# A change to a kernel

A Trainium2 kernel in Tile for eight cores. Each change is traced through the code before it is run; then its result is given, and at the end why.

## The inputs

From the reference program:

~~~python
kernel_name = 'mk_conv_seq_d1_conv_nchw512_b19259'
_drawn_inputs = setup_float32
def setup_float32(seed: int = 0):
    np.random.seed(seed)
    _w = jnp.asarray
    def _rec_inputs():
        import jax
        import jax.numpy as jnp
        _gk = jax.random.key(0)
        x = 7.22e-05 + 1 * jax.random.normal(jax.random.fold_in(_gk, 1), (16, 512, 32, 32), jnp.float32)
        return x
    x = _rec_inputs()
    def _L0_conv_setup():
        import jax, jax.numpy as jnp
        import numpy as np
        C = 512
        NUM_HEADS = 8
        HEAD_DIM = C // NUM_HEADS
        GROUPS = 32
        EPS = 1e-05
        def _group_norm(x, w, b):
            N, Cc, H, W = x.shape
            xg = x.reshape(N, GROUPS, Cc // GROUPS, H, W)
            mean = xg.mean(axis=(2, 3, 4), keepdims=True)
            var = xg.var(axis=(2, 3, 4), keepdims=True)
            xg = (xg - mean) * jax.lax.rsqrt(var + EPS)
            return xg.reshape(N, Cc, H, W) * w[None, :, None, None] + b[None, :, None, None]
        key = jax.random.key(0)
        ks = jax.random.split(key, 7)
        N, H, W = (16, 32, 32)
        x = jax.random.normal(ks[0], (N, C, H, W), dtype=jnp.float32)
        norm_w = jax.random.normal(ks[1], (C,), dtype=jnp.float32) * 0.02 + 1.0
        norm_b = jax.random.normal(ks[2], (C,), dtype=jnp.float32) * 0.02
        qkv_w = jax.random.normal(ks[3], (3 * C, C), dtype=jnp.float32) * (1.0 / np.sqrt(C))
        qkv_b = jax.random.normal(ks[4], (3 * C,), dtype=jnp.float32) * 0.02
        proj_w = jax.random.normal(ks[5], (C, C), dtype=jnp.float32) * (1.0 / np.sqrt(C))
        proj_b = jax.random.normal(ks[6], (C,), dtype=jnp.float32) * 0.02
        return {'x': x, 'norm_w': norm_w, 'norm_b': norm_b, 'qkv_w': qkv_w, 'qkv_b': qkv_b, 'proj_w': proj_w, 'proj_b': proj_b}
    _L0_conv_all = _L0_conv_setup()
    _L0_conv_in = {k: v for k, v in _L0_conv_all.items() if k in ('norm_w', 'norm_b', 'qkv_w', 'qkv_b', 'proj_w', 'proj_b', )}
    del _L0_conv_all
    return {
        "x": x,
        "L0_conv_norm_w": _L0_conv_in["norm_w"],
        "L0_conv_norm_b": _L0_conv_in["norm_b"],
        "L0_conv_qkv_w": _L0_conv_in["qkv_w"],
        "L0_conv_qkv_b": _L0_conv_in["qkv_b"],
        "L0_conv_proj_w": _L0_conv_in["proj_w"],
        "L0_conv_proj_b": _L0_conv_in["proj_b"],
    }
def setup_float32(seed=0):
    import zlib
    import numpy as np
    out = dict(_drawn_inputs(seed))
    spreads = {}
    factors = {'L0_conv_norm_w': 8.0,
     'L0_conv_qkv_b': 2.894,
     'L0_conv_proj_b': 21.776,
     'L0_conv_norm_b': 2.891}
    for name, (base, spread) in spreads.items():
        noise = np.random.default_rng([zlib.crc32(name.encode()), seed]).standard_normal(out[name].shape)
        drawn = base * np.exp(spread * noise) if base else spread * noise
        out[name] = jnp.asarray(drawn.astype(out[name].dtype))
    for name, factor in factors.items():
        out[name] = (out[name] * factor).astype(out[name].dtype)
    return out
def setup_inputs():
    return {k: jnp.asarray(v).astype(jnp.bfloat16) for k, v in setup_float32(0).items()}
~~~

## The kernel

This version passes the check below.

~~~python
import numpy as np
import concourse.bass as bass
from concourse import mybir
from concourse.libnrt import (
    PhysicalAddress,
    get_dma_mask_from_physical,
    logical_to_physical_core_id,
)
F16 = mybir.dt.float16
BF16 = mybir.dt.bfloat16
F32 = mybir.dt.float32
AF = mybir.ActivationFunctionType
ALU = mybir.AluOpType
AX = mybir.AxisListType
ENG = mybir.EngineType
NB = 2
C = 512
S = 1024
CHUNKS = {0: ((0, 512), (512, 512)), 1: ((0, 512), (512, 256), (768, 256))}
XCH = 256
NP = 4
NT = 8
LAG = 6
EPS = 1e-5
def input_shard_spec():
    return {"x": (("core_a", "core_b", "hbm"), None, None, None)}
def _constants():
    t = np.zeros((128, 128 + 128 + 4), np.float32)
    t[:, :128] = np.eye(128)
    for p in range(128):
        g = p // 16
        t[p, 128 + g * 16:128 + (g + 1) * 16] = 1.0 / 16.0
    for p in range(128):
        if p % 64 < 4:
            t[p, 256 + p % 64] = 1.0
    return t
class _Kernel:
    def __init__(self, tc, ins, outs):
        self.tc, self.nc = tc, tc.nc
        self.ins = ins
        self.out = outs[0][:, :, :, :].rearrange("n c h w -> n c (h w)")
    def setup(self, stack):
        tc, nc, ins = self.tc, self.nc, self.ins
        pool = stack.enter_context(tc.sbuf_pool(name="main", bufs=1))
        self.pool = pool
        self.ps_s = stack.enter_context(tc.psum_pool(name="ps_s", bufs=2))
        self.ps_r = stack.enter_context(tc.psum_pool(name="ps_r", bufs=4))
        self.raw = stack.enter_context(tc.sbuf_pool(name="raw", bufs=1))
        x = ins["x"][:, :, :, :].rearrange("n (t p) h w -> n p t (h w)", p=128)
        self.xb = [pool.tile([128, 4, S], BF16, name=f"xb{b}") for b in range(NB)]
        self.h = [pool.tile([128, 4, S], F16, name=f"h{b}") for b in range(NB)]
        self.wqkv = pool.tile([128, 4, 3 * C], F16, name="wqkv")
        self.wproj = pool.tile([128, 4, C], F16, name="wproj")
        self.q = [[pool.tile([128, S], F16, name=f"q{b}{p}") for p in range(NP)] for b in range(NB)]
        self.k = [[pool.tile([128, S], F16, name=f"k{b}{p}") for p in range(NP)] for b in range(NB)]
        self.v = [pool.tile([128, NT, 8, 65], F16, name=f"v{b}") for b in range(NB)]
        self.recv = [pool.tile([128, 7, 4 * XCH], BF16, name=f"recv{i}") for i in range(2)]
        self.nx = 0
        tab = pool.tile([128, 260], BF16, name="tab")
        nc.scalar.dma_start(out=tab[:], in_=nc.inline_tensor(_constants().astype(mybir.dt.np(BF16)), name="tab_const")[:, :])
        for t in range(4):
            nc.sync.dma_start(out=self.xb[0][:, t, :], in_=x[0, :, t, :])
        rows = pool.tile([24, 128], BF16, name="rows")
        for i, (nm, n) in enumerate((("L0_conv_norm_w", 4), ("L0_conv_norm_b", 4), ("L0_conv_proj_b", 4), ("L0_conv_qkv_b", 12))):
            nc.gpsimd.dma_start(out=rows[4 * i:4 * i + n, :], in_=ins[nm][:].rearrange("(t p) -> t p", p=128))
        wr = self.wr = self.raw.tile([128, 12, C], BF16, name="wr")
        wp = self.wp = self.raw.tile([128, 4, C], BF16, name="wp")
        wsrc = ins["L0_conv_qkv_w"][:, :].rearrange("(t p) c -> p t c", p=128)
        for sl in (slice(0, 8, 4), slice(8, 12), slice(1, 8, 4), slice(2, 8, 4), slice(3, 8, 4)):
            nc.sync.dma_start(out=wr[:, sl, :], in_=wsrc[:, sl, :])
        for t in range(0, 4, 2):
            nc.sync.dma_start(out=self.xb[1][:, t:t + 2, :], in_=x[1, :, t:t + 2, :])
        nc.sync.dma_start(out=wp[:], in_=ins["L0_conv_proj_w"][:, :].rearrange("(t p) c -> p t c", p=128))
        self.ident_b = tab[:, 0:128]
        self.ident_h = pool.tile([128, 128], F16, name="ident_h")
        self.gmat = pool.tile([128, 128], F32, name="gmat")
        self.ones = pool.tile([128, 128], BF16, name="ones")
        self.mask = pool.tile([128, 4], F32, name="mask")
        self.mt = [pool.tile([128, 128], BF16, name=f"mt{i}") for i in range(2)]
        self.nh = pool.tile([128, 4], F32, name="nh")
        warm = pool.tile([128, 1], F32, name="warm")
        self.scr = self.raw.tile([128, S], BF16, name="scr")
        self.vec = pool.tile([128, 24], F32, name="vec")
        self.qb8 = pool.tile([128, 4], F32, name="qb8")
        self.bv = pool.tile([128, 4], F16, name="bv")
        self.pbias = pool.tile([128, 4], F32, name="pbias")
        with tc.manual_schedule(engines={ENG.PE, ENG.DVE, ENG.Activation, ENG.Pool}):
            nc.gpsimd.memset(self.nh[:], -0.5)
            nc.scalar.activation(warm[:], self.nh[:, 0:1], AF.Exp)
            nc.gpsimd.memset(self.ones[:], 1.0)
            for i in range(2):
                nc.gpsimd.memset(self.mt[i][:], 0.0)
                nc.gpsimd.memset(self.v[i][:, :, :, 64:65], 1.0)
            nc.gpsimd.tensor_copy(self.gmat[:], tab[:, 128:256])
            nc.gpsimd.tensor_copy(self.mask[:], tab[:, 256:260])
            nc.gpsimd.tensor_copy(self.ident_h[:], tab[:, :128])
            self.begin_stats(0)
            self.act_stat(0, 1, 0), self.act_stat(0, 1, 1)
            self.bn(0, 0, 0), self.bn(0, 0, 1), self.bn_end(0, 0)
            self.bn(0, 2, 0), self.bn(0, 2, 1), self.bn_end(0, 2)
            vp = self.ps_r.tile([128, 24], BF16, name="vp", tag="r")
            nc.tensor.transpose(vp[:], rows[:], self.ident_b[:24, :24])
            nc.vector.tensor_copy(self.vec[:], vp[:])
            self.bn_neg(0, 1)
            self.bn(0, 3, 0), self.bn(0, 3, 1), self.bn_end(0, 3)
            self.wt(wr, 0, self.wqkv), self.wt(wr, 4, self.wqkv)
            self.group(0)
            self.group2(0)
            self.group3(0)
            for t, eng in ((0, nc.vector), (2, nc.scalar), (1, nc.vector), (3, nc.vector)):
                self.hnorm(0, t, eng)
            nc.vector.tensor_scalar(self.qb8[:], self.vec[:, 12:16], 0.125, None, op0=ALU.mult)
        self.ptp = stack.enter_context(tc.sbuf_pool(name="ptp", bufs=2))
        self.wk = stack.enter_context(tc.sbuf_pool(name="wk", bufs=2))
    def wt(self, src, o, dst):
        nc = self.nc
        pw = self.ps_r.tile([128, 4, 128], BF16, name="pw", tag="r")
        for t in range(4):
            nc.tensor.transpose(pw[:, t, :], src[:, o, t * 128:(t + 1) * 128], self.ident_b)
        nc.scalar.copy(dst[:, :, o * 128:(o + 1) * 128], pw[:])
    def f_pbias(self):
        nc = self.nc
        nc.vector.tensor_copy(self.bv[:], self.vec[:, 20:24])
        pb = self.ps_r.tile([128, 4], F32, name="pb", tag="r")
        for o in range(4):
            for t in range(4):
                nc.tensor.matmul(pb[:, o:o + 1], lhsT=self.wproj[:, t, o * 128:(o + 1) * 128], rhs=self.bv[:, t:t + 1], start=(t == 0), stop=(t == 3))
        nc.vector.tensor_tensor(self.pbias[:], pb[:], self.vec[:, 8:12], op=ALU.add)
    def begin_stats(self, b):
        pool = self.pool
        if b == 0:
            self.st, self.mv, self.gs, self.var, self.rs, self.sc, self.sh = ({} for _ in range(7))
        self.st[b] = pool.tile([128, 4, 2, 6], F32, name=f"st{b}")
        self.mv[b] = pool.tile([128, 4, 3], F32, name=f"mv{b}")
        self.gs[b] = pool.tile([128, 4, 3], F32, name=f"gs{b}")
        for nm, dst in (("var", self.var), ("rs", self.rs), ("sc", self.sc), ("sh", self.sh)):
            dst[b] = pool.tile([128, 4], F32, name=f"{nm}{b}")
    def bn(self, b, t, i):
        self.nc.vector.bn_stats(self.st[b][:, t, i, :], self.xb[b][:, t, i * 512:(i + 1) * 512])
    def act_stat(self, b, t, i):
        func, scale = ((AF.Identity, 1.0 / S), (AF.Square, 1.0 / 32.0))[i]
        self.nc.scalar.activation(self.scr[:], self.xb[b][:, t, :], func, scale=scale, accum_out=self.mv[b][:, t, i:i + 1])
    def bn_end(self, b, t):
        nc, mv = self.nc, self.mv[b]
        nc.vector.bn_aggr(mv[:, t, 0:2], self.st[b][:, t, :, :])
        nc.vector.scalar_tensor_tensor(mv[:, t, 1:2], mv[:, t, 0:1], mv[:, t, 0:1], mv[:, t, 1:2], op0=ALU.mult, op1=ALU.add)
        self.bn_neg(b, t)
    def bn_neg(self, b, t):
        mv = self.mv[b]
        self.nc.vector.tensor_scalar(mv[:, t, 2:3], mv[:, t, 0:1], -1.0, None, op0=ALU.mult)
    def group(self, b):
        gp = self.ps_r.tile([128, 12], F32, name="gp", tag="r")
        self.nc.tensor.matmul(gp[:], lhsT=self.gmat[:], rhs=self.mv[b][:].rearrange("p t k -> p (t k)"), start=True, stop=True)
        self.gp = gp
    def group2(self, b):
        nc, gs, var = self.nc, self.gs[b], self.var[b]
        nc.vector.tensor_copy(gs[:].rearrange("p t k -> p (t k)"), self.gp[:])
        for t in range(4):
            nc.vector.scalar_tensor_tensor(var[:, t:t + 1], gs[:, t, 0:1], gs[:, t, 2:3], gs[:, t, 1:2], op0=ALU.mult, op1=ALU.add)
        nc.vector.tensor_scalar(var[:], var[:], 0.0, EPS, op0=ALU.max, op1=ALU.add)
        nc.gpsimd.tensor_tensor(self.rs[b][:], var[:], self.nh[:], op=ALU.pow)
    def group3(self, b):
        nc, gs, sc, sh = self.nc, self.gs[b], self.sc[b], self.sh[b]
        nc.vector.tensor_tensor(sc[:], self.rs[b][:], self.vec[:, 0:4], op=ALU.mult)
        nc.vector.tensor_tensor(sh[:], gs[:, :, 0], sc[:], op=ALU.mult)
        nc.vector.tensor_tensor(sh[:], self.vec[:, 4:8], sh[:], op=ALU.subtract)
    def hnorm(self, b, t, eng):
        sc, sh = self.sc[b][:, t:t + 1], self.sh[b][:, t:t + 1]
        if eng is self.nc.scalar:
            eng.activation(self.h[b][:, t, :], self.xb[b][:, t, :], AF.Identity, scale=sc, bias=sh)
        else:
            eng.tensor_scalar(self.h[b][:, t, :], self.xb[b][:, t, :], sc, sh, op0=ALU.mult, op1=ALU.add)
    def f_qk(self, kind, b, p, half):
        nc = self.nc
        ps = self.ps_r.tile([128, 512], F32, name="ps_qk", tag="r")
        o = p if kind == "q" else 4 + p
        sl = slice(half * 512, half * 512 + 512)
        for t in range(4):
            nc.tensor.matmul(ps[:], lhsT=self.wqkv[:, t, o * 128:(o + 1) * 128], rhs=self.h[b][:, t, sl], start=(t == 0), stop=(t == 3))
        if kind == "q":
            nc.scalar.activation(self.q[b][p][:, sl], ps[:], AF.Identity, bias=self.qb8[:, p:p + 1], scale=0.125)
        else:
            nc.scalar.copy(self.k[b][p][:, sl], ps[:])
    def f_v(self, b, tt):
        nc = self.nc
        ps = self.ps_r.tile([128, 512], F32, name="ps_v", tag="r")
        for t in range(4):
            nc.tensor.matmul(ps[:], lhsT=self.h[b][:, t, tt * 128:(tt + 1) * 128], rhs=self.wqkv[:, t, 1024:1536], start=(t == 0), stop=(t == 3))
        nc.scalar.copy(self.v[b][:, tt, :, 0:64], ps[:].rearrange("p (h d) -> p h d", d=64))
    def f_mt(self, j):
        nc = self.nc
        nt = self.jobs[j][3]
        ps = self.ps_r.tile([128, 128], F32, name="ps_mt", tag="r")
        nc.tensor.matmul(ps[:], lhsT=self.mt[j % 2][:], rhs=self.ident_b, start=True, stop=True)
        ms = self.wk.tile([128, 128], BF16, name="ms")
        nc.scalar.copy(ms[:], ps[:])
        r = self.wk.tile([128, 4, 128], BF16, name="rrow", bufs=3)
        for i in range(nt):
            nc.vector.tensor_scalar(r[:, i, :], ms[:], self.mask[:, i:i + 1], None, op0=ALU.mult)
        self.r[j] = r
    def f_pv(self, j, hd):
        nc = self.nc
        b, c, p, nt, _ = self.jobs[j]
        pt = self.pt[j][hd]
        ps = self.ps_r.tile([128, 4, 65], F32, name="ps_pv", tag="r")
        for i in range(nt):
            for t in range(NT):
                nc.tensor.matmul(ps[:, i, :], lhsT=pt[:, t, i * 128:(i + 1) * 128], rhs=self.v[b][:, t, 2 * p + hd, :], start=(t == 0), stop=(t == NT - 1))
        rc = self.wk.tile([128, 4], F32, name=f"rc{hd}")
        nc.vector.reciprocal(rc[:, :nt], ps[:, :nt, 64])
        if hd == 0:
            self.on[j] = self.wk.tile([128, 4, 128], F16, name="on")
        nc.vector.tensor_tensor(self.on[j][:, :nt, hd * 64:hd * 64 + 64], ps[:, :nt, 0:64], rc[:, :nt].unsqueeze(2).to_broadcast([128, nt, 64]), op=ALU.mult)
    def f_ot(self, j):
        nc = self.nc
        b, c, p, nt, _ = self.jobs[j]
        w = nt * 128
        if p == 0:
            self.ot[b, c] = self.wk.tile([128, 4, 512], F16, name="ot")
        ps = self.ps_r.tile([128, 512], F16, name="ps_ot", tag="r")
        for i in range(nt):
            nc.tensor.transpose(ps[:, i * 128:(i + 1) * 128], self.on[j][:, i, :], self.ident_h[:])
        nc.scalar.copy(self.ot[b, c][:, p, :w], ps[:, :w])
    def f_proj(self, b, c, o):
        nc = self.nc
        c0, w = CHUNKS[b][c]
        if o == 0:
            self.y[b, c] = [self.wk.tile([128, 4, XCH], BF16, name="y", bufs=3) for _ in range(w // XCH)]
        ps = self.ps_r.tile([128, 512], F32, name="ps_y", tag="r")
        for p in range(4):
            nc.tensor.matmul(ps[:, :w], lhsT=self.wproj[:, p, o * 128:(o + 1) * 128], rhs=self.ot[b, c][:, p, :w], start=(p == 0), stop=(p == 3))
        for e, y in enumerate(self.y[b, c]):
            sl = slice(e * XCH, (e + 1) * XCH)
            nc.vector.scalar_tensor_tensor(y[:, o, :], ps[:, sl], self.pbias[:, o:o + 1], self.xb[b][:, o, c0 + e * XCH:c0 + (e + 1) * XCH], op0=ALU.add, op1=ALU.add)
        if o == 3:
            for e, y in enumerate(self.y[b, c]):
                self.exchange(b, c0 + e * XCH, y)
    def f_last_a(self, b, c, p):
        nc = self.nc
        c0, w = CHUNKS[b][c]
        if p == 0:
            self.acc = [self.ps_s.tile([128, S], F32, name="ps_s", tag="s") for _ in range(2)]
        for o in range(4):
            nc.tensor.matmul(self.acc[o // 2][:, (o % 2) * 512:(o % 2) * 512 + w], lhsT=self.wproj[:, p, o * 128:(o + 1) * 128], rhs=self.ot[b, c][:, p, :w], start=(p == 0), stop=(p == 3))
    def f_last_b(self, b, c):
        nc = self.nc
        c0, w = CHUNKS[b][c]
        y = self.wk.tile([128, 4, XCH], BF16, name="y", bufs=3)
        for o in range(4):
            nc.vector.scalar_tensor_tensor(y[:, o, :], self.acc[o // 2][:, (o % 2) * 512:(o % 2) * 512 + w], self.pbias[:, o:o + 1], self.xb[b][:, o, c0:c0 + w], op0=ALU.add, op1=ALU.add)
        self.exchange(b, c0, y)
    def exchange(self, b, s0, y):
        tc, nc = self.tc, self.nc
        recv = self.recv[self.nx % 2]
        self.nx += 1
        view = lambda n: self.out[n, :, s0:s0 + XCH].rearrange("(t p) s -> p t s", p=128)
        with tc.collective(replica_groups=[list(range(8))], shared_outs=[recv[:]], sems=7, alternate_barrier_sems=True) as cc:
            for arm in tc.SwitchCoreId([ENG.Pool, ENG.SP], n=128):
                rank = arm.logical % 8
                base = arm.logical - rank
                phys = lambda r: logical_to_physical_core_id(base + r, 0)
                mask = lambda r: get_dma_mask_from_physical(phys(r), phys(0))
                if rank == 0:
                    cc.wait_entry_barrier(synchronizes=[recv[:]])
                    nc.sync.dma_start(out=view(b), in_=y[:])
                    for r in range(1, 8):
                        cc.wait_inc(cc.sems[r - 1], bin(mask(r)).count("1"), acquire=[recv[:, r - 1, :]])
                        nc.sync.dma_start(out=view(2 * r + b), in_=recv[:, r - 1, :].rearrange("p (t s) -> p t s", t=4))
                else:
                    dst = PhysicalAddress.from_phys(phys(0), node_id=0)
                    cc.remote_dma(
                        recv[:, rank - 1, :],
                        y[:].rearrange("p t s -> p (t s)"),
                        remote_sem=cc.sems[rank - 1],
                        pid=dst.pnc,
                        routing_id=dst.rid,
                        dma_engine_mask=mask(rank),
                    )
    def step(self, n):
        nc = self.nc
        nsteps = len(self.steps)
        s_units, t_units = ([], []), ([], [])
        after = []
        if n < nsteps:
            j, i = self.steps[n]
            b, c, p, nt, s0 = self.jobs[j]
            q, k = self.q[b][p], self.k[b][p]
            for hd in range(2):
                r = slice(hd * 64, hd * 64 + 64)
                ps = self.ps_s.tile([128, S], F32, name="ps_s", tag="s")
                for half in range(2):
                    s_units[hd].append(lambda ps=ps, r=r, half=half: nc.tensor.matmul(
                        ps[:, half * 512:half * 512 + 512],
                        lhsT=q[r, s0 + i * 128:s0 + i * 128 + 128],
                        rhs=k[r, half * 512:half * 512 + 512], start=True, stop=True))
                after.append(lambda ps=ps, hd=hd: nc.vector.tensor_reduce(
                    self.mt[j % 2][:, hd * 64 + i:hd * 64 + i + 1], ps[:], axis=AX.X, op=ALU.max, negate=True))
        m = n - LAG
        exps = []
        if 0 <= m < nsteps:
            jt, it = self.steps[m]
            bt, ct, p_t, nt_t, st = self.jobs[jt]
            w = nt_t * 128
            per = 512 // w
            if it == 0:
                self.pt[jt] = [self.ptp.tile([128, NT, w], BF16, name=f"pt{hd}") for hd in range(2)]
            qt, kt = self.q[bt][p_t], self.k[bt][p_t]
            rr = self.r[jt]
            for u, hd in ((0, 1), (0, 0), (1, 1), (1, 0)):
                t0 = (2 * it + u) * per
                r = slice(hd * 64, hd * 64 + 64)
                ps = self.ps_r.tile([128, per, w], F32, name="ps_t", tag="r")
                for e in range(per):
                    t = t0 + e
                    t_units[hd].append(lambda ps=ps, r=r, t=t, e=e: nc.tensor.matmul(
                        ps[:, e, :], lhsT=kt[r, t * 128:(t + 1) * 128], rhs=qt[r, st:st + w], start=True, stop=False))
                    t_units[hd].append(lambda ps=ps, r=r, e=e, nt_t=nt_t: nc.tensor.matmul(
                        ps[:, e, :], lhsT=self.ones[r, :], rhs=rr[r, :nt_t, :].rearrange("p a b -> p (a b)"), start=False, stop=True))
                exps.append(lambda ps=ps, t0=t0, hd=hd: nc.scalar.activation(self.pt[jt][hd][:, t0:t0 + per, :], ps[:], AF.Exp))
        lane0 = s_units[0] + t_units[0]
        lane1 = t_units[1] + s_units[1]
        for a in range(max(len(lane0), len(lane1))):
            for lane in (lane0, lane1):
                if a < len(lane):
                    lane[a]()
        for f in after:
            f()
        for f in exps:
            f()
    def run(self):
        tc, nc = self.tc, self.nc
        self.jobs = [(b, c, p, CHUNKS[b][c][1] // 128, CHUNKS[b][c][0]) for b in range(NB) for c in range(len(CHUNKS[b])) for p in range(NP)]
        self.steps = [(j, i) for j, job in enumerate(self.jobs) for i in range(job[3])]
        first = {}
        for n, (j, i) in enumerate(self.steps):
            first.setdefault(j, n)
        nj = len(self.jobs)
        self.r, self.pt, self.on, self.ot, self.y = {}, {}, {}, {}, {}
        tasks = []
        QK, PV, OT, MT = 1060, 265, 66, 60
        add = lambda lo, hi, ns, f: tasks.append((lo, hi, len(tasks), ns, f))
        wr, wp = self.wr, self.wp
        X = 21
        for o in (8, 9, 10, 11):
            add(0, 1, 264, lambda o=o: self.wt(wr, o, self.wqkv))
        for p in range(1, 4):
            for o in (p, 4 + p):
                add(0, 4 * p - 3, 264, lambda o=o: self.wt(wr, o, self.wqkv))
        for o in range(4):
            add(7 + o, 7 + o, 264, lambda o=o: self.wt(wp, o, self.wproj))
        add(12, 12, 100, self.f_pbias)
        for j, (b, c, p, nt, s0) in enumerate(self.jobs):
            need = first[j] - (2 if j else 1)
            lo = -1 if b == 0 else X
            if c == 0:
                for kind, half in (("q", 0), ("k", 0), ("k", 1)):
                    add(lo, need, QK, lambda kind=kind, b=b, p=p, half=half: self.f_qk(kind, b, p, half))
            elif c == 1:
                add(lo, need, QK, lambda b=b, p=p: self.f_qk("q", b, p, 1))
            if c == 0 and p == 0:
                for t in range(NT):
                    add(lo if b else 0, first[j] + 4 + LAG - 1 - (NT - t) // 2, QK, lambda b=b, t=t: self.f_v(b, t))
            e = first[j] + nt
            add(e, e, MT, lambda j=j: self.f_mt(j))
            e += LAG
            add(e, e, PV * nt, lambda j=j: self.f_pv(j, 0))
            e += nt // 4
            add(e, e, PV * nt, lambda j=j: self.f_pv(j, 1))
            add(e + 1, e + 1, OT * nt, lambda j=j: self.f_ot(j))
            if j >= nj - NP:
                add(e + 1, e + 2, 132 * 4, lambda b=b, c=c, p=p: self.f_last_a(b, c, p))
                if p == NP - 1:
                    add(e + 1, e + 2, 0, lambda b=b, c=c: self.f_last_b(b, c))
            elif p == NP - 1:
                for o in range(4):
                    add(e + 2 + o, e + 4 + o, 264 * nt, lambda b=b, c=c, o=o: self.f_proj(b, c, o))
        self.begin_stats(1)
        for t in range(2):
            add(8 + 3 * t, 8 + 3 * t, 0, lambda t=t: self.bn(1, t, 0))
            add(10 + 3 * t, 10 + 3 * t, 0, lambda t=t: (self.bn(1, t, 1), self.bn_end(1, t)))
            for i in range(2):
                add(8 + 3 * t + 2 * i, 8 + 3 * t + 2 * i, 0, lambda t=t, i=i: self.act_stat(1, 2 + t, i))
        add(15, 15, 0, lambda: [self.bn_neg(1, t) for t in (2, 3)])
        add(16, 16, 0, lambda: self.group(1))
        add(17, 17, 0, lambda: self.group2(1))
        add(18, 18, 0, lambda: self.group3(1))
        for t in range(4):
            add(18, 18, 0, lambda t=t: self.hnorm(1, t, nc.gpsimd))
        last = max(t[1] for t in tasks)
        pending = sorted(tasks, key=lambda t: (t[1], t[2]))
        with tc.manual_schedule(engines={ENG.PE, ENG.DVE, ENG.Activation, ENG.Pool}):
            for n in range(-1, last + 1):
                if n >= 0:
                    self.step(n)
                spent, rest = 0, []
                budget = 1900 if n < LAG else 1600
                for t in pending:
                    lo, hi, _, ns, f = t
                    if lo <= n and (hi <= n or (spent + ns <= budget and n >= 0)):
                        f()
                        spent += ns
                    else:
                        rest.append(t)
                pending = rest
        assert not pending
def kernel(tc, ins, outs):
    from contextlib import ExitStack
    with ExitStack() as stack:
        kern = _Kernel(tc, ins, outs)
        kern.setup(stack)
        kern.run()
~~~

## The check

Each version is built for the chip and then run in the instruction-level simulator with its race detector on. The run must end, and the outputs must be finite and agree with the reference within bounds. A version can fail by a data race, a semaphore race, a deadlock, NaN or inf, wrong values, a read of memory that it has not written, or a refusal by the build. The simulator fills memory that was never written with NaN and refuses most reads of bytes that still belong to an earlier tile. Tile gives a tile its slot at its first write; tiles of one tag take their slots in the order in which the code first writes them, while other ready work may be reordered; a deadlock over slots is found when the kernel is built. The race detector takes semaphore waits and drains, with what follows from them, as order. Queue order serves between TensorE's matmuls and transposes, except in the row-tile case below; on another engine it does not order a compute instruction's write after an earlier compute instruction's read, whatever the distance. It also counts as data races, when nothing orders them, two engines on one PSUM bank and 32-partition quadrant, reads included; two matmuls from different row tiles of one tiling mode into one bank and quadrant; and two Pool instructions in which different Q7 cores both read or both write the same 16 partitions, the cores being counted from each operand's start partition. A wait on an engine's compute instruction covers its earlier compute instructions. Most reads of SBUF or PSUM bytes last written under another tensor's name are refused, padding included.

## Change 1, to the kernel above

~~~diff
--- before.py
+++ after.py
@@ -18,9 +18,9 @@
 S = 1024
 CHUNKS = {0: ((0, 512), (512, 512)), 1: ((0, 512), (512, 256), (768, 256))}
 XCH = 256
-NP = 4
+NQ = 2
 NT = 8
-LAG = 6
+LAG = 10
 EPS = 1e-5
 def input_shard_spec():
     return {"x": (("core_a", "core_b", "hbm"), None, None, None)}
@@ -31,8 +31,8 @@
         g = p // 16
         t[p, 128 + g * 16:128 + (g + 1) * 16] = 1.0 / 16.0
     for p in range(128):
-        if p % 64 < 4:
-            t[p, 256 + p % 64] = 1.0
+        if p % 32 < 4:
+            t[p, 256 + p % 32] = 1.0
     return t
 class _Kernel:
     def __init__(self, tc, ins, outs):
@@ -43,44 +43,52 @@
         tc, nc, ins = self.tc, self.nc, self.ins
         pool = stack.enter_context(tc.sbuf_pool(name="main", bufs=1))
         self.pool = pool
-        self.ps_s = stack.enter_context(tc.psum_pool(name="ps_s", bufs=2))
+        self.ps_s = stack.enter_context(tc.psum_pool(name="ps_s", bufs=4))
         self.ps_r = stack.enter_context(tc.psum_pool(name="ps_r", bufs=4))
-        self.raw = stack.enter_context(tc.sbuf_pool(name="raw", bufs=1))
+        self.ptp = stack.enter_context(tc.sbuf_pool(name="ptp", bufs=2))
+        self.wk = stack.enter_context(tc.sbuf_pool(name="wk", bufs=2))
         x = ins["x"][:, :, :, :].rearrange("n (t p) h w -> n p t (h w)", p=128)
         self.xb = [pool.tile([128, 4, S], BF16, name=f"xb{b}") for b in range(NB)]
-        self.h = [pool.tile([128, 4, S], F16, name=f"h{b}") for b in range(NB)]
+        h = pool.tile([128, 4, S], F16, name="h")
+        self.h = [h, h]
         self.wqkv = pool.tile([128, 4, 3 * C], F16, name="wqkv")
         self.wproj = pool.tile([128, 4, C], F16, name="wproj")
-        self.q = [[pool.tile([128, S], F16, name=f"q{b}{p}") for p in range(NP)] for b in range(NB)]
-        self.k = [[pool.tile([128, S], F16, name=f"k{b}{p}") for p in range(NP)] for b in range(NB)]
+        self.q = [[pool.tile([128, S], F16, name=f"q{b}{p}") for p in range(4)] for b in range(NB)]
+        self.k = [[pool.tile([128, S], F16, name=f"k{b}{p}") for p in range(4)] for b in range(NB)]
         self.v = [pool.tile([128, NT, 8, 65], F16, name=f"v{b}") for b in range(NB)]
-        self.recv = [pool.tile([128, 7, 4 * XCH], BF16, name=f"recv{i}") for i in range(2)]
-        self.nx = 0
+        self.recv = pool.tile([128, 7, 4 * XCH], BF16, name="recv")
         tab = pool.tile([128, 260], BF16, name="tab")
         nc.scalar.dma_start(out=tab[:], in_=nc.inline_tensor(_constants().astype(mybir.dt.np(BF16)), name="tab_const")[:, :])
         for t in range(4):
             nc.sync.dma_start(out=self.xb[0][:, t, :], in_=x[0, :, t, :])
-        rows = pool.tile([24, 128], BF16, name="rows")
-        for i, (nm, n) in enumerate((("L0_conv_norm_w", 4), ("L0_conv_norm_b", 4), ("L0_conv_proj_b", 4), ("L0_conv_qkv_b", 12))):
-            nc.gpsimd.dma_start(out=rows[4 * i:4 * i + n, :], in_=ins[nm][:].rearrange("(t p) -> t p", p=128))
-        wr = self.wr = self.raw.tile([128, 12, C], BF16, name="wr")
-        wp = self.wp = self.raw.tile([128, 4, C], BF16, name="wp")
+        rows = pool.tile([20, 128], BF16, name="rows")
+        for i, (nm, s0) in enumerate((("L0_conv_norm_w", 0), ("L0_conv_norm_b", 0), ("L0_conv_proj_b", 0), (None, 0), ("L0_conv_qkv_b", 2 * C))):
+            if nm:
+                nc.gpsimd.dma_start(out=rows[4 * i:4 * i + 4, :], in_=ins[nm][s0:s0 + C].rearrange("(t p) -> t p", p=128))
+        qb = ins["L0_conv_qkv_b"][0:C].rearrange("(q g a d) -> q a g d", q=2, g=4, a=2)
+        for Q in range(NQ):
+            nc.gpsimd.dma_start(out=rows[12 + 2 * Q:14 + 2 * Q, :].rearrange("a (g d) -> a g d", g=4), in_=qb[Q])
+        wr = self.wr = self.ptp.tile([128, NT, 512], BF16, name="wr", tag="pt2")
+        wv = self.wv = self.ptp.tile([128, NT, 512], BF16, name="wv", tag="pt3")
         wsrc = ins["L0_conv_qkv_w"][:, :].rearrange("(t p) c -> p t c", p=128)
-        for sl in (slice(0, 8, 4), slice(8, 12), slice(1, 8, 4), slice(2, 8, 4), slice(3, 8, 4)):
-            nc.sync.dma_start(out=wr[:, sl, :], in_=wsrc[:, sl, :])
+        for a in (0, 4):
+            nc.sync.dma_start(out=wr[:, a:a + 2, :], in_=wsrc[:, a:a + 2, :])
+        nc.sync.dma_start(out=wv[:, 0:4, :], in_=wsrc[:, 8:12, :])
+        for a in (2, 6):
+            nc.sync.dma_start(out=wr[:, a:a + 2, :], in_=wsrc[:, a:a + 2, :])
         for t in range(0, 4, 2):
             nc.sync.dma_start(out=self.xb[1][:, t:t + 2, :], in_=x[1, :, t:t + 2, :])
-        nc.sync.dma_start(out=wp[:], in_=ins["L0_conv_proj_w"][:, :].rearrange("(t p) c -> p t c", p=128))
+        nc.sync.dma_start(out=wv[:, 4:8, :], in_=ins["L0_conv_proj_w"][:, :].rearrange("(t p) c -> p t c", p=128))
         self.ident_b = tab[:, 0:128]
         self.ident_h = pool.tile([128, 128], F16, name="ident_h")
         self.gmat = pool.tile([128, 128], F32, name="gmat")
         self.ones = pool.tile([128, 128], BF16, name="ones")
         self.mask = pool.tile([128, 4], F32, name="mask")
-        self.mt = [pool.tile([128, 128], BF16, name=f"mt{i}") for i in range(2)]
+        self.mt = [pool.tile([128, 2, 4, 4], BF16, name=f"mt{i}") for i in range(2)]
         self.nh = pool.tile([128, 4], F32, name="nh")
         warm = pool.tile([128, 1], F32, name="warm")
-        self.scr = self.raw.tile([128, S], BF16, name="scr")
-        self.vec = pool.tile([128, 24], F32, name="vec")
+        self.scr = pool.tile([128, S], BF16, name="scr")
+        self.vec = pool.tile([128, 20], F32, name="vec")
         self.qb8 = pool.tile([128, 4], F32, name="qb8")
         self.bv = pool.tile([128, 4], F16, name="bv")
         self.pbias = pool.tile([128, 4], F32, name="pbias")
@@ -98,29 +106,37 @@
             self.act_stat(0, 1, 0), self.act_stat(0, 1, 1)
             self.bn(0, 0, 0), self.bn(0, 0, 1), self.bn_end(0, 0)
             self.bn(0, 2, 0), self.bn(0, 2, 1), self.bn_end(0, 2)
-            vp = self.ps_r.tile([128, 24], BF16, name="vp", tag="r")
-            nc.tensor.transpose(vp[:], rows[:], self.ident_b[:24, :24])
+            vp = self.ps_r.tile([128, 20], BF16, name="vp", tag="r")
+            nc.tensor.transpose(vp[:], rows[:], self.ident_b[:20, :20])
             nc.vector.tensor_copy(self.vec[:], vp[:])
             self.bn_neg(0, 1)
             self.bn(0, 3, 0), self.bn(0, 3, 1), self.bn_end(0, 3)
-            self.wt(wr, 0, self.wqkv), self.wt(wr, 4, self.wqkv)
+            for o in (0, 1, 4, 5):
+                self.wt_qk(o)
             self.group(0)
             self.group2(0)
             self.group3(0)
-            for t, eng in ((0, nc.vector), (2, nc.scalar), (1, nc.vector), (3, nc.vector)):
+            for t, eng in ((2, nc.gpsimd), (0, nc.vector), (1, nc.vector), (3, nc.vector)):
                 self.hnorm(0, t, eng)
             nc.vector.tensor_scalar(self.qb8[:], self.vec[:, 12:16], 0.125, None, op0=ALU.mult)
-        self.ptp = stack.enter_context(tc.sbuf_pool(name="ptp", bufs=2))
-        self.wk = stack.enter_context(tc.sbuf_pool(name="wk", bufs=2))
-    def wt(self, src, o, dst):
+    def wt(self, o, src, dst):
         nc = self.nc
         pw = self.ps_r.tile([128, 4, 128], BF16, name="pw", tag="r")
         for t in range(4):
-            nc.tensor.transpose(pw[:, t, :], src[:, o, t * 128:(t + 1) * 128], self.ident_b)
+            nc.tensor.transpose(pw[:, t, :], src[:, t * 128:(t + 1) * 128], self.ident_b)
         nc.scalar.copy(dst[:, :, o * 128:(o + 1) * 128], pw[:])
+    def wt_qk(self, o):
+        nc = self.nc
+        pw = self.ps_r.tile([128, 4, 2, 2, 32], BF16, name="pw", tag="r")
+        for t in range(4):
+            nc.tensor.transpose(pw[:, t].rearrange("p h a d -> p (h a d)"), self.wr[:, o, t * 128:(t + 1) * 128], self.ident_b)
+        c0 = (o // 2) * 256 + (o % 2) * 64
+        for a in range(2):
+            dst = self.wqkv[:, :, c0 + a * 128:c0 + a * 128 + 64].rearrange("p t (h d) -> p t h d", d=32)
+            nc.scalar.copy(dst, pw[:, :, :, a, :])
     def f_pbias(self):
         nc = self.nc
-        nc.vector.tensor_copy(self.bv[:], self.vec[:, 20:24])
+        nc.vector.tensor_copy(self.bv[:], self.vec[:, 16:20])
         pb = self.ps_r.tile([128, 4], F32, name="pb", tag="r")
         for o in range(4):
             for t in range(4):
@@ -151,10 +167,9 @@
     def group(self, b):
         gp = self.ps_r.tile([128, 12], F32, name="gp", tag="r")
         self.nc.tensor.matmul(gp[:], lhsT=self.gmat[:], rhs=self.mv[b][:].rearrange("p t k -> p (t k)"), start=True, stop=True)
-        self.gp = gp
+        self.nc.vector.tensor_copy(self.gs[b][:].rearrange("p t k -> p (t k)"), gp[:])
     def group2(self, b):
         nc, gs, var = self.nc, self.gs[b], self.var[b]
-        nc.vector.tensor_copy(gs[:].rearrange("p t k -> p (t k)"), self.gp[:])
         for t in range(4):
             nc.vector.scalar_tensor_tensor(var[:, t:t + 1], gs[:, t, 0:1], gs[:, t, 2:3], gs[:, t, 1:2], op0=ALU.mult, op1=ALU.add)
         nc.vector.tensor_scalar(var[:], var[:], 0.0, EPS, op0=ALU.max, op1=ALU.add)
@@ -191,36 +206,37 @@
         nc = self.nc
         nt = self.jobs[j][3]
         ps = self.ps_r.tile([128, 128], F32, name="ps_mt", tag="r")
-        nc.tensor.matmul(ps[:], lhsT=self.mt[j % 2][:], rhs=self.ident_b, start=True, stop=True)
+        nc.tensor.matmul(ps[:], lhsT=self.mtw[j][:], rhs=self.ident_b, start=True, stop=True)
         ms = self.wk.tile([128, 128], BF16, name="ms")
         nc.scalar.copy(ms[:], ps[:])
         r = self.wk.tile([128, 4, 128], BF16, name="rrow", bufs=3)
         for i in range(nt):
             nc.vector.tensor_scalar(r[:, i, :], ms[:], self.mask[:, i:i + 1], None, op0=ALU.mult)
         self.r[j] = r
-    def f_pv(self, j, hd):
-        nc = self.nc
-        b, c, p, nt, _ = self.jobs[j]
-        pt = self.pt[j][hd]
+    def f_pv(self, j, g):
+        nc = self.nc
+        b, c, Q, nt, _ = self.jobs[j]
+        pt = self.pt[j][g]
         ps = self.ps_r.tile([128, 4, 65], F32, name="ps_pv", tag="r")
         for i in range(nt):
             for t in range(NT):
-                nc.tensor.matmul(ps[:, i, :], lhsT=pt[:, t, i * 128:(i + 1) * 128], rhs=self.v[b][:, t, 2 * p + hd, :], start=(t == 0), stop=(t == NT - 1))
-        rc = self.wk.tile([128, 4], F32, name=f"rc{hd}")
+                nc.tensor.matmul(ps[:, i, :], lhsT=pt[:, t, i * 128:(i + 1) * 128], rhs=self.v[b][:, t, 4 * Q + g, :], start=(t == 0), stop=(t == NT - 1))
+        rc = self.wk.tile([128, 4], F32, name=f"rc{g % 2}")
         nc.vector.reciprocal(rc[:, :nt], ps[:, :nt, 64])
-        if hd == 0:
-            self.on[j] = self.wk.tile([128, 4, 128], F16, name="on")
-        nc.vector.tensor_tensor(self.on[j][:, :nt, hd * 64:hd * 64 + 64], ps[:, :nt, 0:64], rc[:, :nt].unsqueeze(2).to_broadcast([128, nt, 64]), op=ALU.mult)
-    def f_ot(self, j):
-        nc = self.nc
-        b, c, p, nt, _ = self.jobs[j]
+        e = g // 2
+        if g % 2 == 0:
+            self.on[j, e] = self.wk.tile([128, 4, 128], F16, name="on")
+        nc.vector.tensor_tensor(self.on[j, e][:, :nt, (g % 2) * 64:(g % 2) * 64 + 64], ps[:, :nt, 0:64], rc[:, :nt].unsqueeze(2).to_broadcast([128, nt, 64]), op=ALU.mult)
+    def f_ot(self, j, e):
+        nc = self.nc
+        b, c, Q, nt, _ = self.jobs[j]
         w = nt * 128
-        if p == 0:
+        if Q == 0 and e == 0:
             self.ot[b, c] = self.wk.tile([128, 4, 512], F16, name="ot")
         ps = self.ps_r.tile([128, 512], F16, name="ps_ot", tag="r")
         for i in range(nt):
-            nc.tensor.transpose(ps[:, i * 128:(i + 1) * 128], self.on[j][:, i, :], self.ident_h[:])
-        nc.scalar.copy(self.ot[b, c][:, p, :w], ps[:, :w])
+            nc.tensor.transpose(ps[:, i * 128:(i + 1) * 128], self.on[j, e][:, i, :], self.ident_h[:])
+        nc.scalar.copy(self.ot[b, c][:, 2 * Q + e, :w], ps[:, :w])
     def f_proj(self, b, c, o):
         nc = self.nc
         c0, w = CHUNKS[b][c]
@@ -239,20 +255,19 @@
         nc = self.nc
         c0, w = CHUNKS[b][c]
         if p == 0:
-            self.acc = [self.ps_s.tile([128, S], F32, name="ps_s", tag="s") for _ in range(2)]
+            self.acc = [self.ps_s.tile([128, 512], F32, name="ps_s", tag="s") for _ in range(4)]
         for o in range(4):
-            nc.tensor.matmul(self.acc[o // 2][:, (o % 2) * 512:(o % 2) * 512 + w], lhsT=self.wproj[:, p, o * 128:(o + 1) * 128], rhs=self.ot[b, c][:, p, :w], start=(p == 0), stop=(p == 3))
+            nc.tensor.matmul(self.acc[o][:, :w], lhsT=self.wproj[:, p, o * 128:(o + 1) * 128], rhs=self.ot[b, c][:, p, :w], start=(p == 0), stop=(p == 3))
     def f_last_b(self, b, c):
         nc = self.nc
         c0, w = CHUNKS[b][c]
         y = self.wk.tile([128, 4, XCH], BF16, name="y", bufs=3)
         for o in range(4):
-            nc.vector.scalar_tensor_tensor(y[:, o, :], self.acc[o // 2][:, (o % 2) * 512:(o % 2) * 512 + w], self.pbias[:, o:o + 1], self.xb[b][:, o, c0:c0 + w], op0=ALU.add, op1=ALU.add)
+            nc.vector.scalar_tensor_tensor(y[:, o, :], self.acc[o][:, :w], self.pbias[:, o:o + 1], self.xb[b][:, o, c0:c0 + w], op0=ALU.add, op1=ALU.add)
         self.exchange(b, c0, y)
     def exchange(self, b, s0, y):
         tc, nc = self.tc, self.nc
-        recv = self.recv[self.nx % 2]
-        self.nx += 1
+        recv = self.recv
         view = lambda n: self.out[n, :, s0:s0 + XCH].rearrange("(t p) s -> p t s", p=128)
         with tc.collective(replica_groups=[list(range(8))], shared_outs=[recv[:]], sems=7, alternate_barrier_sems=True) as cc:
             for arm in tc.SwitchCoreId([ENG.Pool, ENG.SP], n=128):
@@ -279,101 +294,108 @@
     def step(self, n):
         nc = self.nc
         nsteps = len(self.steps)
-        s_units, t_units = ([], []), ([], [])
-        after = []
+        grp = [slice(32 * g, 32 * g + 32) for g in range(4)]
+        lanes = [[], [], [], []]
+        s_units, t_units = [[] for _ in range(4)], [[] for _ in range(4)]
+        after, exps = [], []
         if n < nsteps:
-            j, i = self.steps[n]
-            b, c, p, nt, s0 = self.jobs[j]
-            q, k = self.q[b][p], self.k[b][p]
-            for hd in range(2):
-                r = slice(hd * 64, hd * 64 + 64)
-                ps = self.ps_s.tile([128, S], F32, name="ps_s", tag="s")
-                for half in range(2):
-                    s_units[hd].append(lambda ps=ps, r=r, half=half: nc.tensor.matmul(
-                        ps[:, half * 512:half * 512 + 512],
-                        lhsT=q[r, s0 + i * 128:s0 + i * 128 + 128],
-                        rhs=k[r, half * 512:half * 512 + 512], start=True, stop=True))
-                after.append(lambda ps=ps, hd=hd: nc.vector.tensor_reduce(
-                    self.mt[j % 2][:, hd * 64 + i:hd * 64 + i + 1], ps[:], axis=AX.X, op=ALU.max, negate=True))
+            j, half, i = self.steps[n]
+            b, c, Q, nt, s0 = self.jobs[j]
+            q, k = self.q[b][2 * Q:2 * Q + 2], self.k[b][2 * Q:2 * Q + 2]
+            for g in range(4):
+                ps = self.ps_s.tile([128, 512], F32, name="ps_s", tag="s")
+                for a in range(2):
+                    s_units[g].append(lambda ps=ps, r=grp[g], a=a: nc.tensor.matmul(
+                        ps[:], lhsT=q[a][r, s0 + i * 128:s0 + i * 128 + 128],
+                        rhs=k[a][r, half * 512:half * 512 + 512], start=(a == 0), stop=(a == 1)))
+                after.append(lambda ps=ps, g=g: nc.vector.tensor_reduce(
+                    self.mt[j % 2][:, half, g, i:i + 1], ps[:], axis=AX.X, op=ALU.max, negate=True))
         m = n - LAG
-        exps = []
         if 0 <= m < nsteps:
-            jt, it = self.steps[m]
-            bt, ct, p_t, nt_t, st = self.jobs[jt]
+            jt = self.steps[m][0]
+            it = m - self.first[jt]
+            bt, ct, Qt, nt_t, st = self.jobs[jt]
             w = nt_t * 128
             per = 512 // w
             if it == 0:
-                self.pt[jt] = [self.ptp.tile([128, NT, w], BF16, name=f"pt{hd}") for hd in range(2)]
-            qt, kt = self.q[bt][p_t], self.k[bt][p_t]
+                self.pt[jt] = [self.ptp.tile([128, NT, w], BF16, name=f"pt{g}") for g in range(4)]
+            qt, kt = self.q[bt][2 * Qt:2 * Qt + 2], self.k[bt][2 * Qt:2 * Qt + 2]
             rr = self.r[jt]
-            for u, hd in ((0, 1), (0, 0), (1, 1), (1, 0)):
-                t0 = (2 * it + u) * per
-                r = slice(hd * 64, hd * 64 + 64)
+            t0 = it * per
+            for g in (2, 3, 0, 1):
                 ps = self.ps_r.tile([128, per, w], F32, name="ps_t", tag="r")
                 for e in range(per):
-                    t = t0 + e
-                    t_units[hd].append(lambda ps=ps, r=r, t=t, e=e: nc.tensor.matmul(
-                        ps[:, e, :], lhsT=kt[r, t * 128:(t + 1) * 128], rhs=qt[r, st:st + w], start=True, stop=False))
-                    t_units[hd].append(lambda ps=ps, r=r, e=e, nt_t=nt_t: nc.tensor.matmul(
-                        ps[:, e, :], lhsT=self.ones[r, :], rhs=rr[r, :nt_t, :].rearrange("p a b -> p (a b)"), start=False, stop=True))
-                exps.append(lambda ps=ps, t0=t0, hd=hd: nc.scalar.activation(self.pt[jt][hd][:, t0:t0 + per, :], ps[:], AF.Exp))
-        lane0 = s_units[0] + t_units[0]
-        lane1 = t_units[1] + s_units[1]
-        for a in range(max(len(lane0), len(lane1))):
-            for lane in (lane0, lane1):
+                    t_units[g].append(lambda ps=ps, r=grp[g], e=e: nc.tensor.matmul(
+                        ps[:, e, :], lhsT=self.ones[r, :], rhs=rr[r, :nt_t, :].rearrange("p a b -> p (a b)"), start=True, stop=False))
+                    for a in range(2):
+                        t_units[g].append(lambda ps=ps, r=grp[g], e=e, a=a: nc.tensor.matmul(
+                            ps[:, e, :], lhsT=kt[a][r, (t0 + e) * 128:(t0 + e + 1) * 128], rhs=qt[a][r, st:st + w],
+                            start=False, stop=(a == 1)))
+                exps.append(lambda ps=ps, g=g: nc.scalar.activation(self.pt[jt][g][:, t0:t0 + per, :], ps[:], AF.Exp))
+        lanes = [s_units[0] + t_units[0], s_units[1] + t_units[1], t_units[2] + s_units[2], t_units[3] + s_units[3]]
+        for a in range(max(len(lane) for lane in lanes)):
+            for lane in lanes:
                 if a < len(lane):
                     lane[a]()
         for f in after:
             f()
+        if after and (half, i) == (1, nt - 1):
+            self.mtw[j] = self.wk.tile([128, 128], BF16, name="mtw")
+            wide = lambda x: self.mt[j % 2][:, x].unsqueeze(2).to_broadcast([128, 4, 8, 4])
+            nc.vector.tensor_tensor(self.mtw[j][:].rearrange("p (g a i) -> p g a i", g=4, i=4), wide(0), wide(1), op=ALU.min)
         for f in exps:
             f()
     def run(self):
         tc, nc = self.tc, self.nc
-        self.jobs = [(b, c, p, CHUNKS[b][c][1] // 128, CHUNKS[b][c][0]) for b in range(NB) for c in range(len(CHUNKS[b])) for p in range(NP)]
-        self.steps = [(j, i) for j, job in enumerate(self.jobs) for i in range(job[3])]
-        first = {}
-        for n, (j, i) in enumerate(self.steps):
+        self.jobs = [(b, c, Q, CHUNKS[b][c][1] // 128, CHUNKS[b][c][0]) for b in range(NB) for c in range(len(CHUNKS[b])) for Q in range(NQ)]
+        self.steps = [(j, half, i) for j, job in enumerate(self.jobs) for half in range(2) for i in range(job[3])]
+        first = self.first = {}
+        for n, (j, _, _) in enumerate(self.steps):
             first.setdefault(j, n)
         nj = len(self.jobs)
-        self.r, self.pt, self.on, self.ot, self.y = {}, {}, {}, {}, {}
+        self.r, self.pt, self.on, self.ot, self.y, self.mtw = ({} for _ in range(6))
         tasks = []
         QK, PV, OT, MT = 1060, 265, 66, 60
         add = lambda lo, hi, ns, f: tasks.append((lo, hi, len(tasks), ns, f))
-        wr, wp = self.wr, self.wp
-        X = 21
-        for o in (8, 9, 10, 11):
-            add(0, 1, 264, lambda o=o: self.wt(wr, o, self.wqkv))
-        for p in range(1, 4):
-            for o in (p, 4 + p):
-                add(0, 4 * p - 3, 264, lambda o=o: self.wt(wr, o, self.wqkv))
+        wr, wv = self.wr, self.wv
+        X = 19
+        for o in (2, 3, 6, 7):
+            add(0, 2, 264, lambda o=o: self.wt_qk(o))
         for o in range(4):
-            add(7 + o, 7 + o, 264, lambda o=o: self.wt(wp, o, self.wproj))
-        add(12, 12, 100, self.f_pbias)
-        for j, (b, c, p, nt, s0) in enumerate(self.jobs):
+            add(0, 6, 264, lambda o=o: self.wt(8 + o, wv[:, o, :], self.wqkv))
+        for o in range(4):
+            add(8 + o, 8 + o, 264, lambda o=o: self.wt(o, wv[:, 4 + o, :], self.wproj))
+        add(13, 13, 100, self.f_pbias)
+        for j, (b, c, Q, nt, s0) in enumerate(self.jobs):
             need = first[j] - (2 if j else 1)
             lo = -1 if b == 0 else X
             if c == 0:
-                for kind, half in (("q", 0), ("k", 0), ("k", 1)):
-                    add(lo, need, QK, lambda kind=kind, b=b, p=p, half=half: self.f_qk(kind, b, p, half))
+                for kind, half, dl in (("q", 0, 0), ("k", 0, 0), ("k", 1, 4)):
+                    for a in range(2):
+                        add(lo, need + dl, QK, lambda kind=kind, b=b, p=2 * Q + a, half=half: self.f_qk(kind, b, p, half))
             elif c == 1:
-                add(lo, need, QK, lambda b=b, p=p: self.f_qk("q", b, p, 1))
-            if c == 0 and p == 0:
+                for a in range(2):
+                    add(lo, need, QK, lambda b=b, p=2 * Q + a: self.f_qk("q", b, p, 1))
+            if c == 0 and Q == 0:
                 for t in range(NT):
-                    add(lo if b else 0, first[j] + 4 + LAG - 1 - (NT - t) // 2, QK, lambda b=b, t=t: self.f_v(b, t))
-            e = first[j] + nt
+                    add(lo if b else 1, first[j] + (13 if b == 0 else LAG + 8 - 1 - (NT - t) // 2), QK, lambda b=b, t=t: self.f_v(b, t))
+            ns = 2 * nt
+            e = first[j] + ns
             add(e, e, MT, lambda j=j: self.f_mt(j))
             e += LAG
-            add(e, e, PV * nt, lambda j=j: self.f_pv(j, 0))
-            e += nt // 4
-            add(e, e, PV * nt, lambda j=j: self.f_pv(j, 1))
-            add(e + 1, e + 1, OT * nt, lambda j=j: self.f_ot(j))
-            if j >= nj - NP:
-                add(e + 1, e + 2, 132 * 4, lambda b=b, c=c, p=p: self.f_last_a(b, c, p))
-                if p == NP - 1:
-                    add(e + 1, e + 2, 0, lambda b=b, c=c: self.f_last_b(b, c))
-            elif p == NP - 1:
+            for g in range(4):
+                at = e + g * nt // 2 if j < nj - 1 else e
+                add(at, at, PV * nt, lambda j=j, g=g: self.f_pv(j, g))
+                if g % 2 == 1:
+                    at += 1
+                    add(at, at, OT * nt, lambda j=j, e=g // 2: self.f_ot(j, e))
+                    if j >= nj - NQ:
+                        add(at + (j < nj - 1), at + (j < nj - 1), 132 * 4, lambda b=b, c=c, p=2 * Q + g // 2: self.f_last_a(b, c, p))
+            if j == nj - 1:
+                add(at, at, 0, lambda b=b, c=c: self.f_last_b(b, c))
+            elif Q == NQ - 1:
                 for o in range(4):
-                    add(e + 2 + o, e + 4 + o, 264 * nt, lambda b=b, c=c, o=o: self.f_proj(b, c, o))
+                    add(at + 1 + o, at + 2 + o, 264 * nt, lambda b=b, c=c, o=o: self.f_proj(b, c, o))
         self.begin_stats(1)
         for t in range(2):
             add(8 + 3 * t, 8 + 3 * t, 0, lambda t=t: self.bn(1, t, 0))
@@ -393,7 +415,7 @@
                 if n >= 0:
                     self.step(n)
                 spent, rest = 0, []
-                budget = 1900 if n < LAG else 1600
+                budget = 1900 if n < LAG + 2 else 1500
                 for t in pending:
                     lo, hi, _, ns, f = t
                     if lo <= n and (hi <= n or (spent + ns <= budget and n >= 0)):
~~~

### Trace

1. The diff, hunk by hunk.
- Constants: `NP` 4 becomes `NQ` 2, `LAG` 6 becomes 10, and the mask is keyed on `p % 32`.
- Setup: `ps_s` gets 4 bufs. `raw` goes; `wr` and `wv` move into `ptp` under tags `pt2` and `pt3`. There is one `h` for both images and one `recv`. `rows` is 20 high and `mt` is [128,2,4,4].
- `wt_qk`: a permuted copy into `wqkv`, so a head splits over two 32-row halves.
- `group`: evacuates `gp` itself.
- `f_mt`, `f_pv`, `f_ot`: read `mtw`, four heads per job, `on` keyed `[j, e]`.
- `f_last_a/b`: four one-bank accumulators.
- `exchange`: the single `recv`.
- `step`: four row lanes, four `ps_s` and four `ps_t` tiles, four `pt` tags, and `mtw` by `min`.
- `run`: new jobs, steps and deadlines, X = 19, new budget.

2. PSUM space and flags. `ps_s` is [128,512] F32, one bank, times 4; `ps_r` is 4 banks; 8 in all. Each lane g writes its own tile from rows 32g to 32g+31, so no bank holds two live row tiles. In `ps_t` with `per` = 2, e = 1's `start=True` clears the bank's bits after e = 0's group has ended, because a lane is serial and matmuls complete in program order (the Trainium skill, tensor engine page).

3. Weight layout. `wr` row p of tile o is h·64 + a·32 + d; `wt_qk` puts it at column (o//2)·256 + a·128 + (o%2)·64 + h·32 + d. That is tile 2Q+a, partition 32g+d, with g = 2(o%2)+h. The bias rows `"(q g a d) -> q a g d"` land at row 12+2Q+a, column 32g+d. They match. `vec[:,16:20]` holds the v bias, from rows 16 to 19.

4. Max row. `mtw` column is 32g + 4a + i; the transpose puts it on partition 32g+4a+i. The mask selects p%32 = i, so one row per group contributes. `min` of two negated maxima is the negated maximum. `wide` gives [128,4,8,4], three free dims on each operand. For nt = 2 the columns i = 2, 3 are old but finite, and `range(nt)` skips them.

5. Does the shared `h` get overwritten before image 0 is projected? `hnorm(1)` is at n = 18, while job 3's q has deadline 22. Running the budget:
- n = 0: four `wt_qk` and three v weights (1848). n = 1: k1 of job 0 and the last v weight. n = 2: the second k1.
- n = 3 to 6: job 1's q and k0, one each. n = 7 and 8: its k1.
- n = 9 to 12: one `f_v` each. n = 13: the other four, forced. n = 14: job 2's two q.
- n = 15: job 3's first q. n = 16: 60 + 1060, the second.
So the last reader is issued at 16, and image 1's projections have lo 19. Tile's tracked dependence covers the write after read. Closed.

6. SBUF. `ptp` goes from 2 tags × 2 × 8 KiB to 4 × 2 × 8 KiB, +32 KiB; `h` gives back 8, `recv` 14, and `wr`/`wp` 16. Net shrinkage, apart from 512 bytes of `mtw`.

7. Do `wr` and `wv` block `pt2`/`pt3`? `wr` is last read at n = 2 and `wv` at n = 11. Job 0's `pt` takes the second slot at n = 10, and job 1's `pt` at n = 18 needs the first, free by then. Closed.

8. `pt` slots later. Steps per job are 2·nt: jobs 0–5 start at 0, 8, 16, 24, 32, 40; the two-tile jobs 6–9 at 48, 52, 56, 60. `pt[j]` is first written at first + 10:
- job 4 at 42, job 5 at 50, job 6 at 58, job 7 at 62.
`f_pv` runs at `e + g * nt // 2`, with e = first + 2nt + 10:
- job 4: 50, 52, 54, 56. Job 5: e = 58, so 58, 60, 62, 64. Job 6: e = 62, so 62, 63, 64, 65.
For job 6 at 58, job 4's four tiles are read by 56. For job 7 at 62, is a slot free in every tag? Tags `pt0` and `pt1`: job 5's tiles are read at 58 and 60, free. Tag `pt2`: held by job 5 (read at 62, in the tasks after `step(62)`) and job 6 (read at 64). Tag `pt3`: held by job 5 (read at 64) and job 6 (read at 65). Both are full when `step(62)` issues its exps.

9. Can the readers still get ahead? `lo` = `hi` = `at`, so no budget pulls a `f_pv` earlier. `step(62)` allocates four `ps_t` of tag `r`, all four `ps_r` banks. Their only reader is the exp, issued in the order g = 2, 3, 0, 1. The g = 2 exp writes `pt[7][2]` and needs job 5's `pt2` slot, which is released by `f_pv(5, 2)`. That task's `ps_pv` is also tag `r`, first written after the four `ps_t`, and needs one of them released by an exp. ScalarE is in the `manual_schedule` engines and its queue is strict FIFO, so the g = 0 and g = 1 exps sit behind the blocked one. The ring is: exp g = 2 → slot `pt2` → `f_pv(5, 2)` → slot `r` → exps of step 62. `pt3` is worse, needing `f_pv(5, 3)` two steps later.

10. Does the smaller width help? Job 7's `pt` is 4 KiB, but a tag has 2 slots at maximum size, so two tiles fill it whatever their width. How `manual_schedule` orders engines is not printed; its engine list is taken as code order.

11. Remaining places.
- `on`: job 6's second tile at 64 follows its own `f_ot` of e = 0 in the same step, so a slot comes free from the pool.
- `ot`: [1,2] at 72 needs [1,0], whose last `f_proj` is due by 70.
- `acc`: opens after step 63's last score tile.
- `recv`: each exchange declares it in `shared_outs` and waits on the entry barrier; one buffer costs overlap.

12. Weighing. Layout, flags, shared `h` and space hold on the page. The slot ring at n = 62 follows from fixed task times and code order, and would be met when the kernel is built, before any value is computed. The forecast is a deadlock over slots; the residual doubt is whether exps could be reordered past the blocked one.

Verdict before the run: it deadlocks (chance of passing: 12 in 100).

### Result

The version deadlocked.

~~~text
concourse.bass_interp.DeadlockException: Deadlock detected!
Tile pt2_5304 (needed by I-5346, InstActivation from kernel.py::334) is waiting for a slot of tag 'pt2' (without tag= or offset=, a tile's tag is its name) of pool 'ptp' (bufs=2); all of that tag's slots are held by pt2_3767, pt2_5020.
Tile ps_pv_5350 (needed by I-5351, InstMatmult from kernel.py::223) is waiting for a slot of tag 'r' of pool 'ps_r' (bufs=4); all of that tag's slots are held by ps_t_5306, ps_t_5307, ps_t_5308, ps_t_5309.
If the tiles on a line above must be live at the same time, raise bufs= for their tag or give some of them another tag.
Core 0, ins I-5347, InstActivation from kernel.py::334 deadlocked waiting for instruction I-5346, InstActivation from kernel.py::334 to start in instruction I-5347
Core 0, ins I-5348, InstActivation from kernel.py::334 deadlocked waiting for instruction I-5347, InstActivation from kernel.py::334 to start in instruction I-5348
Core 0, ins I-5352, InstMatmult from kernel.py::223 deadlocked waiting for instruction I-5351, InstMatmult from kernel.py::223 to start in instruction I-5352
Core 0, ins I-5353, InstMatmult from kernel.py::223 deadlocked waiting for instruction I-5352, InstMatmult from kernel.py::223 to start in instruction I-5353
Core 0, ins I-5358, InstMatmult from kernel.py::223 deadlocked waiting for instruction I-5357, InstMatmult fro
~~~

## Trying a fix

Steps 8 and 9 hold. I-5346 is the g = 2 exp of `step(62)`, for job 7; `pt2_3767` and `pt2_5020` are the tiles of jobs 5 and 6. `ps_pv_5350` is that of `f_pv(5, 2)`. Job 5's reads must end by 61, so their spacing must follow job 6's width.

~~~diff
--- before.py
+++ after.py
@@ -385,5 +385,5 @@
             e += LAG
             for g in range(4):
-                at = e + g * nt // 2 if j < nj - 1 else e
+                at = e + g * self.jobs[j + 1][3] // 2 if j < nj - 1 else e
                 add(at, at, PV * nt, lambda j=j, g=g: self.f_pv(j, g))
                 if g % 2 == 1:
~~~

Only job 5 moves: its `f_pv` calls fall at 58, 59, 60 and 61, before `step(62)` claims `pt[7]`. Its `f_ot` calls fall at 60 and 62, so the two `on` slots suffice, and `f_proj` is due from 64 to 67. Jobs 8 and 9 find slots freed at 65 and 69. SBUF and PSUM totals stay the same. What the deadlock kept from running remains the risk: the single `recv`, and the values of the new layout. Both look sound. Chance of passing: 79 in 100.

The patched version passed the check.

The run confirms that job 5's reads at 58 to 61 clear both the slots and the `'r'` ring, and that the single `recv` and the new layout pass; the patched version was not run on a chip. "Must follow job 6's width" is too strong: any `pt2` and `pt3` reads done by step 61 would do. The patch cures the fault. It gives up job 5's two-step spacing of `f_pv`; no other job's times change.

## Why change 1 failed

The rule comes from the message and the code: a tag of `ptp` has 2 slots, so the first write of job j + 2's tile waits for the last reader of job j's tile of that tag. Issuing every such reader before that step is enough; a later one deadlocks where, as here, it needs a slot of tag `'r'` and the blocked exp and those queued behind it hold all four. The room before that step is set by the next job's length, not by the job's own. The kernel before change 1 had two `pt` tags and read the second at `e += nt // 4`: one step later for a four-tile job, in the same step for a two-tile job.

On a chip. The build stops while the instructions are being ordered, so no program exists and nothing reaches a chip.

The trace in hindsight. The forecast was right, and for the real cause. Step 8 decided it, with job 5 at "58, 60, 62, 64" against job 7 at 62; step 9 closed the ring through tag `'r'`.

Step 7 is false in "`wr` is last read at n = 2". The deadline is 2, but all four remaining `wt_qk` run at n = 0, as step 5 itself counts (7 × 264 = 1848). Its conclusion stands.

Step 10 took the ScalarE order on a guess, since the code of `manual_schedule` is not printed. The message settles it: I-5347 waits for I-5346 to start. That also settles the doubt left in step 12 about reordered exps. The patched version's pass bears out the places that steps 5, 7 and 11 closed.

To carry over. When jobs of different length share a pool tag, list for each job the step that first writes its tile and the step of its last reader, and check the place where a long job is followed by short ones. Check also whether that reader needs a slot of a second pool that the blocked instruction holds.
